# Graph attention layer with residual, layer norms and neighbour max pooling

A Trainium2 kernel in raw Bass, and a series of changes to it. Each change is traced through the code, then its result is given.

`edge_attention` packs adjacency bits with PE matmuls, and the Vector engine turns them into edge blocks of 128 positions, batch by batch, with the selection matrices `Rm` kept in a ring of `RING` slots. The Scalar engine converts the adjacency and takes the exponentials, Pool builds the constants and raises variances to the power -0.5, and PE moves values between rows and edges. `edge_max` then gathers the normalised rows for each edge, scans for the running maximum and uses `OL` to place each row's last value in its column. The engines are ordered by counting semaphores: `consts` for the Pool constants other than `ident`, `chain` through `mark`, `need` and `step` inside the Vector stream, and others for the hand-overs elsewhere. A count of edges that did not fit selects the dense `general_path` when it is above zero.

## The inputs

The reference program's inputs, by name, type and shape:

~~~text
x: float32 [4096, 128]
adj: int32 [4096, 4096]
L0_gnn_W: float32 [128, 128]
L0_gnn_a: float32 [1, 4, 64]
~~~

## The kernel

This version passes the check below. Parts that the changes do not touch are left out, as marked.

~~~python
from contextlib import ExitStack
import concourse.bass as bass
from concourse import mybir
F32 = mybir.dt.float32
I32 = mybir.dt.int32
I16 = mybir.dt.int16
BF16 = mybir.dt.bfloat16
F16 = mybir.dt.float16
ALU = mybir.AluOpType
ACT = mybir.ActivationFunctionType
AX = mybir.AxisListType.X
P = 128
ALPHA = 0.2
NEG_INF = -9000000000000000.0
EPS = 1e-05
class Chain:
    def __init__(self, eng, sem, base=0):
        self.eng, self.sem, self.base, self.n = eng, sem, base, 0
    def step(self, ins):
        self.n += 1
        ins.then_inc(self.sem, 1)
        self.eng.wait_ge(self.sem, self.base + self.n)
def general_path(nc, x, adj, W, a, out):
    N, D = x.shape
    H = a.shape[1]
    HD = a.shape[2] // 2
    T = N // P
    TG = 4
    NGRP = T // TG
    WX = D + 2 * H
    x_v = x.rearrange("(t p) d -> p t d", p=P)
    out_v = out.rearrange("(t p) d -> p t d", p=P)
    with ExitStack() as top:
        def sb(name, shape, dt=F32):
            return top.enter_context(nc.sbuf_tensor(name, shape, dt))
        ps = top.enter_context(nc.psum_tensor("ps", [P, 8, 512], F32))
# ... lines 37 to 57 left out
        def layernorm(tag, load_x):
            with ExitStack() as ctx:
                def sem(name):
                    return ctx.enter_context(nc.semaphore(f"{tag}_{name}"))
# ... lines 62 to 68 left out
                def _(sp):
                    if load_x:
                        sp.dma_start(wx[:, 0:D], W).then_inc(w_in, 16)
                        sp.dma_start(abc[:, :], a.rearrange("o h k -> o (h k)").broadcast_to([P, 2 * D])).then_inc(w_in, 16)
                        sp.dma_start(xs[:, :, :], x_v).then_inc(x_in, 16)
                @block.gpsimd
                def _(pool):
                    if load_x:
                        nc.gpsimd.memset(ident[:, :], 0.0).then_inc(id0, 1)
                        pool.wait_ge(id0, 1)
                        nc.gpsimd.affine_select(out=ident[:, :], in_=ident[:, :], compare_op=ALU.not_equal, fill=1.0,
                                                base=0, pattern=[[-1, P]], channel_multiplier=1).then_inc(id1, 1)
                G = 8
                NC_ = T // G
                @block.vector
                def _(dve):
                    ch = Chain(dve, chain)
                    if load_x:
                        dve.wait_ge(w_in, 32)
                        for k in range(2):
                            ch.step(nc.vector.tensor_tensor(
                                wa[:, :, k, :], abc[:, :].rearrange("p (h s d) -> p h s d", h=H, s=2)[:, :, k, :],
                                wx[:, 0:D].rearrange("p (h d) -> p h d", h=H), ALU.mult))
                        nc.vector.tensor_reduce(wx[:, D:D + H], wa[:, :, 1, :], AX, ALU.add).then_inc(wx_ready, 1)
                        nc.vector.tensor_reduce(wx[:, D + H:D + 2 * H], wa[:, :, 0, :], AX, ALU.add).then_inc(wx_ready, 1)
                        dve.wait_ge(wx_ready, 2)
                        nc.vector.tensor_copy(wab[:, :, :], wx[:, D:D + H].rearrange("p (h o) -> p h o", o=1).broadcast_to([P, H, P])).then_inc(wx_ready, 1)
                        dve.wait_ge(x_in, 16)
                    for c in range(NC_):
# ... lines 98 to 100 left out
                        nc.vector.tensor_tensor(hn[:, g, :], xs[:, g, :],
                                                st[:, 0, g].rearrange("p (t o) -> p t o", o=1).broadcast_to([P, G, D]),
                                                ALU.subtract).then_inc(centred, 1)
                        dve.wait_ge(sq_done, c + 1)
                        ch.step(nc.vector.tensor_reduce(st[:, 1, g], u[:, c * G * D:(c + 1) * G * D].rearrange("p (t d) -> p t d", d=D), AX, ALU.add))
                        nc.vector.tensor_scalar(st[:, 2, g], st[:, 1, g], 1.0 / D, EPS, ALU.mult, ALU.add).then_inc(var_ready, 1)
                        dve.wait_ge(std_ready, c + 1)
                        ch.step(nc.vector.reciprocal(st[:, 2, g], st[:, 3, g]))
                        nc.vector.scalar_tensor_tensor(
                            out=hn[:, g, :], in0=hn[:, g, :], scalar=0.0,
                            in1=st[:, 2, g].rearrange("p (t o) -> p t o", o=1).broadcast_to([P, G, D]),
                            op0=ALU.max, op1=ALU.mult).then_inc(h_ready, 1)
                @block.scalar
                def _(act):
# ... lines 115 to 121 left out
                    for g in range(NGRP):
                        act.wait_ge(tr_done, g + 1)
                        nc.scalar.copy(hT[:, g * 512:(g + 1) * 512], ps[:, g % 2, :]).then_inc(hT_ready, 1)
                        if load_x:
                            act.wait_ge(mm_done, g + 1)
                            nc.scalar.copy(whx[:, g * TG:g * TG + TG, :].rearrange("p (b k) w -> p b (k w)", b=2),
                                           ps[:, 2 + 2 * (g % 2):4 + 2 * (g % 2), 0:2 * WX]).then_inc(whx_ready, 1)
                    if load_x:
                        for h in range(H):
# ... lines 131 to 134 left out
                def _(pe):
# ... lines 136 to 153 left out
                    if load_x:
                        for h in range(H):
                            for c in range(N // 512):
# ... lines 157 to 159 left out
                                nc.tensor.matmul(ps[:, 6 + c % 2, :], wab[:, h, :], hT[:, c * 512:(c + 1) * 512],
                                                 start=True, stop=True).then_inc(mm_done, 1)
        def dense_attention():
            with ExitStack() as ctx:
                def sem(name):
                    return ctx.enter_context(nc.semaphore(f"g0_{name}"))
# ... lines 166 to 169 left out
                C = T // 4
                STEPS = 2 + H * 6 + 4
                @block.sync
                def _(sp):
                    with sp.Fori(0, T) as t:
                        sp.wait_ge(tile_done, t + 1)
                        sp.dma_start(adjt[:, :], adj[bass.ds(t * P, P), :]).then_inc(adj_in, 16)
                @block.vector
                def _(dve):
                    nc.vector.memset(hp[:, :], 0.0).then_inc(tile_done, 1)
                    dve.wait_ge(tile_done, 1)
                    with dve.Fori(0, T) as t:
# ... lines 182 to 185 left out
                        for h in range(H):
# ... lines 187 to 190 left out
                            ch.step(nc.vector.tensor_tensor(u[:, :], u[:, :], negm[:, :], ALU.add))
                            nc.vector.tensor_reduce(nmax[:, h:h + 1], u[:, :], AX, ALU.max, negate=True).then_inc(e_ready, 1)
                            dve.wait_ge(p_ready, t * H + h + 1)
                            ch.step(nc.vector.reciprocal(rinv[:, h:h + 1], rsum[:, h:h + 1]))
                            dve.wait_ge(acc_done, t * H + h + 1)
                            ch.step(nc.vector.tensor_scalar(hp[:, h * HD:(h + 1) * HD], ps[:, 4, 0:HD], rinv[:, h:h + 1], None, ALU.mult))
                        xt = xs[:, bass.ds(t, 1), :].rearrange("p o d -> p (o d)")
                        nc.vector.tensor_scalar(u[:, 0:D], hp[:, :], 0.0, None, ALU.min).then_inc(elu_in, 1)
                        dve.wait_ge(elu_out, t + 1)
                        ch.step(nc.vector.scalar_tensor_tensor(out=u[:, 0:D], in0=hp[:, :], scalar=0.0, in1=u[:, D:2 * D], op0=ALU.max, op1=ALU.add))
                        ch.step(nc.vector.tensor_scalar(u[:, 0:D], u[:, 0:D], -1.0, None, ALU.add))
                        ch.step(nc.vector.tensor_scalar(hp[:, :], xt, 1.0, None, ALU.mult))
                        ch.step(nc.vector.tensor_tensor(hp[:, :], hp[:, :], u[:, 0:D], ALU.add))
                        nc.vector.tensor_scalar(xt, hp[:, :], 1.0, None, ALU.mult).then_inc(tile_done, 1)
                        dve.wait_ge(tile_done, t + 2)
                @block.scalar
                def _(act):
                    with act.Fori(0, T) as t:
                        for h in range(H):
                            act.wait_ge(e_ready, t * H + h + 1)
                            nc.scalar.activation(u[:, :], u[:, :], ACT.Exp, bias=nmax[:, h:h + 1],
                                                 accum_out=rsum[:, h:h + 1]).then_inc(p_ready, 1)
                            for c in range(C):
                                n = h * C + c
                                act.wait_ge(pT_done, t * (H * C) + n + 1)
                                nc.scalar.copy(pT[:, n % 2, :], ps[:, n % 2, :]).then_inc(pT_ready, 1)
                        act.wait_ge(elu_in, t + 1)
                        nc.scalar.activation(u[:, D:2 * D], u[:, 0:D], ACT.Exp).then_inc(elu_out, 1)
# ... lines 219 to 223 left out
                            def transposes(c):
                                n = h * C + c
                                for k in range(4):
                                    last = nc.tensor.transpose(ps[:, n % 2, k * P:(k + 1) * P],
                                                               u[:, (c * 4 + k) * P:(c * 4 + k + 1) * P], ident[:, :])
                                last.then_inc(pT_done, 1)
# ... lines 230 to 242 left out
        def dense_max():
            with ExitStack() as ctx:
                def sem(name):
                    return ctx.enter_context(nc.semaphore(f"g1_{name}"))
                NB = 4
# ... lines 248 to 252 left out
                def _(sp):
                    with sp.Fori(0, N // NB) as i:
                        for b in range(NB):
                            sp.wait_ge(copied, i * NB + NB)
                            sp.dma_start(tb[:, b, :].bitcast(I32), adj[bass.ds(i * NB + b, 1), :].broadcast_to([P, N])).then_inc(mask_in[b], 16)
                    sp.wait_ge(summed, T)
                    sp.dma_start(out_v, hn[:, :, :]).then_inc(out_done, 16)
                    sp.wait_ge(out_done, 16)
                @block.vector
                def _(dve):
                    nc.vector.memset(pooled[:, 0:NB], 0.0).then_inc(copied, NB)
                    dve.wait_ge(copied, NB)
                    with dve.Fori(0, N // NB) as i:
                        for b in range(NB):
                            dve.wait_ge(mask_in[b], i * 16 + 16)
                            nc.vector.memset(pooled[:, NB:NB + 1], 0.0)
                            nc.vector.tensor_tensor_reduce(out=u[:, :], in0=hT[:, :], in1=tb[:, b, :].bitcast(I32), scale=1.0, scalar=0.0,
                                                           op0=ALU.mult, op1=ALU.max, accum_out=pooled[:, b:b + 1]).then_inc(row_done, 1)
                            dve.wait_ge(row_done, i * NB + b + 1)
                        nc.vector.tensor_scalar(outT[:, bass.ds(i * NB, NB)], pooled[:, 0:NB], 1.0, None, ALU.mult).then_inc(copied, NB)
                        dve.wait_ge(copied, i * NB + 2 * NB)
                    for t in range(T):
# ... lines 275 to 277 left out
                def _(pe):
                    pe.wait_ge(copied, N + NB)
                    for t in range(T):
                        if t >= 4:
                            pe.wait_ge(summed, t - 3)
                        nc.tensor.transpose(ps[:, t % 4, 0:P], outT[:, t * P:(t + 1) * P], ident[:, :]).then_inc(tr_done, 1)
# ... lines 284 to 287 left out
def edge_batches(tiles):
    blocks = {1: 11, 2: 9, 3: 7, 4: 7, 5: 6, 6: 6}
    def unit(t):
        b = blocks.get(t, 5 if t < 11 else 4 if t < 21 else 3)
        return (t, 0, 1, 24 if t < 4 else 16, 8 if t < 4 else 4, b)
    hubs = [(0, r, 8, 32, 4, 3) for r in range(8)]
    cuts = [1, 2, 4, 7, 11, 16, 21, 27, tiles]
    return [hubs[0:4], hubs[4:8]] + [[unit(t) for t in range(a, b)] for a, b in zip(cuts, cuts[1:])]
BITS = 8
BIG = 1e30
# ... lines 298 to 331 left out
    def whole(self, k):
        return [] if k == 0 or not 0 <= k < self.nb else [0, 1] if k == 1 else [k]
    def tiles(self, k):
        return sorted({u[0] for j in self.whole(k) for u in self.batches[j]})
def edge_path(nc, x, adj, W, a, out, top, missed):
    N, D = x.shape
    H = a.shape[1]
    HD = a.shape[2] // 2
    T = N // P
    WX = D + 2 * H
    C = N // BITS
    plan = Plan(T)
    RING = plan.ring
    NV, NB, NBT = plan.n, plan.blocks, plan.nb
    MAXB = max(g[5] for g in plan.groups)
    MW = 7
    NA = 4
    wh_table = nc.dram_tensor("wh_table", [N, WX], F32).ap()
    h1_table = nc.dram_tensor("h1_table", [N, D], F32).ap()
# ... lines 351 to 354 left out
    def sb(name, shape, dt=F32):
        return top.enter_context(nc.sbuf_tensor(name, shape, dt))
    ps = top.enter_context(nc.psum_tensor("psf", [P, 8, 512], F32))
    ident = sb("identf", [P, P])
    identb = sb("identb", [P, P], BF16)
    iota = sb("iota", [P, MAXB * P], I16)
    xs = sb("xsf", [P, T, D])
    idx = sb("idx", [P, NB], I32)
    meta = sb("meta", [P, NB, 3])
    kq = sb("kq", [P, NB])
    rowq = sb("rowq", [P, NB])
    last_q = sb("last_q", [P, NB])
    keep = sb("keep", [P, NB])
    def edge_attention():
      with ExitStack() as ctx:
        def sbl(name, shape, dt=F32):
            return ctx.enter_context(nc.sbuf_tensor(name, shape, dt))
        def sem(name):
            return ctx.enter_context(nc.semaphore(name))
        U = max(len(b) for b in plan.batches)
        XW = max(len(b) * (b[0][3] + MW) for b in plan.batches)
        SK = max(sum(u[5] for u in b) * b[0][3] for b in plan.batches)
        UK = max(len(b) * b[0][3] for b in plan.batches)
        SIZE = max(plan.size)
        adjt = sbl("adjf", [P, NA, N // 2], I32)
        adjb = sbl("adjb", [P, 2, N], BF16)
        Rm = sbl("Rm", [P, RING, P], BF16)
        OQ = sbl("OQ", [P, RING, P])
        G = sbl("G", [P, RING, WX])
        ge = sbl("ge", [P, 2, MAXB * P], BF16)
        hn = G[:, 0:T, 0:D]
        whsum = G[:, 40:44, 0:D]
        hTb = OQ[:, 0:8, :]
        whx = OQ[:, 28:28 + -(-T * WX // P), :].rearrange("p a b -> p (a b)")[:, 0:T * WX].rearrange("p (t w) -> p t w", w=WX)
        tri = sbl("tri", [P, P])
        packw = sbl("packw", [P, BITS, P], BF16)
        ones_b = sbl("ones_b", [1, P], BF16)
        cnum = sbl("cnum", [1, C], F16)
        avg = sbl("avg", [P, P])
        maskk = sbl("maskk", [P, BITS], I32)
        qpos = sbl("qpos", [P, MAXB])
        rown = sbl("rown", [P, 1])
        X = sbl("X", [P, 2, XW])
        Xb = sbl("Xb", [P, 3, XW], BF16)
        s_all = sbl("s_all", [P, T, H])
        wd = sbl("wd", [P, 2, U, 64])
        wi = sbl("wi", [P, UK], I32)
        cand = sbl("cand", [P, UK * BITS], I32)
        valid = sbl("valid", [P, 3, UK])
        endr = sbl("endr", [P, U])
        eq = sbl("eq", [P, 2, SK], BF16)
        sq = sbl("sq", [P, RING, H])
        jq = sbl("jq", [P, 5, SIZE])
        e = sbl("e", [P, RING, H])
        dq = sbl("dq", [P, RING, H])
        E2 = sbl("E2", [P, SK * H])
        em = sbl("em", [P, UK, H])
        prod = E2[:, 0:SK]
        Xr = wsel = em[:, :, :].rearrange("p k h -> p (k h)")
# ... lines 414 to 422 left out
        mn = sbl("mn", [P, U, D])
        ex = mn
        h1b = sbl("h1b", [P, 2, U, D])
        mwh = sbl("mwh", [P, D])
        stats = sbl("stats", [P, T, 6])
        agg = sbl("agg", [P, T, 2])
        veps = sbl("veps", [P, T])
        rstd = sbl("rstd", [P, T])
        half = sbl("half", [P, T])
        wx = sbl("wxf", [P, WX])
        abc = OQ[:, 24:26, :].rearrange("p a b -> p (a b)")
        wa = OQ[:, 26:28, :].rearrange("p a b -> p (a b)").rearrange("p (h s d) -> p h s d", h=H, s=2)
        w_in, x_in = sem("w_in"), [sem(f"x_in{c}") for c in range(4)]
        adj_in = [sem(f"adj_in{b}") for b in range(NA)]
        adj_bf, packed, words_used = sem("adj_bf"), sem("packed"), sem("words_used")
        consts, pchain, chain = sem("consts"), sem("pchain"), sem("chain")
        packw_ready, wx_ready = sem("packw_ready"), sem("wx_ready")
        var0_ready, rstd0_ready, c0_ready = sem("var0_ready"), sem("rstd0_ready"), sem("c0_ready")
        tr0_done, hT_ready, mm0_done, whx_ready = sem("tr0_done"), sem("hT_ready"), sem("mm0_done"), sem("whx_ready")
# ... lines 442 to 451 left out
        block = ctx.enter_context(nc.Block("edges0"))
        oq_n = [0]
        for k in range(NBT):
            oq_n.append(oq_n[-1] + -(-plan.size[k] // 8))
        gat_need, tot = [], [0, 0]
        for k in range(NBT):
            tot[k % 2] += 16 * plan.size[k]
            gat_need.append(tot[k % 2])
        POINTS = 4
        NCONST = 1 + BITS + 6 + 1
        def taken(k, j):
            if k < 0:
                return len(plan.batches[0])
            if k + 1 >= NBT:
                return plan.n
            return plan.unit0[k + 1] + len(plan.batches[k + 1]) * (j + 1) // POINTS
        def words_free(k, j):
            n = taken(k, j)
            return min(max([t for t in range(T) if plan.last[t] < n], default=-1) + 2, T - 1)
        @block.sync
        def _(sp):
            sp.dma_start(wx[:, 0:D], W).then_inc(w_in, 16)
            sp.dma_start(abc[:, :], a.rearrange("o h k -> o (h k)").broadcast_to([P, 2 * D])).then_inc(w_in, 16)
            for c in range(4):
                g = slice(c * T // 4, (c + 1) * T // 4)
                sp.dma_start(xs[:, g, :], x_v[:, g, :]).then_inc(x_in[c], 16)
            def load_adj(m):
                if m >= NA:
                    sp.wait_ge(adj_bf, m - NA + 1)
                t, c = m // 2, (m % 2) * (N // 2)
                sp.dma_start(adjt[:, m % NA, :], adj[t * P:(t + 1) * P, c:c + N // 2]).then_inc(adj_in[m % NA], 16)
# ... lines 483 to 487 left out
        def _(pool):
            ch = Chain(pool, pchain)
            ch.step(nc.gpsimd.memset(ident[:, :], 0.0))
            nc.gpsimd.affine_select(out=ident[:, :], in_=ident[:, :], compare_op=ALU.not_equal, fill=1.0,
                                    base=0, pattern=[[-1, P]], channel_multiplier=1).then_inc(ident_ready, 1)
            nc.gpsimd.memset(half[:, :], -0.5).then_inc(consts, 1)
            for k in range(BITS):
                nc.gpsimd.memset(maskk[:, k:k + 1], (1 << (9 + k)) + C - 1).then_inc(consts, 1)
            nc.gpsimd.iota(cnum[:, :], pattern=[[1, C]], base=0, channel_multiplier=0,
                           allow_small_or_imprecise_dtypes=True).then_inc(consts, 1)
            nc.gpsimd.memset(ones_b[:, :], 1.0).then_inc(consts, 1)
            nc.gpsimd.iota(qpos[:, :], pattern=[[P, MAXB]], base=0, channel_multiplier=1,
                           allow_small_or_imprecise_dtypes=True).then_inc(consts, 1)
            nc.gpsimd.iota(iota[:, :], pattern=[[1, MAXB * P]], base=0, channel_multiplier=0,
                           allow_small_or_imprecise_dtypes=True).then_inc(consts, 1)
            nc.gpsimd.iota(rown[:, :], pattern=[[0, 1]], base=1, channel_multiplier=1,
                           allow_small_or_imprecise_dtypes=True).then_inc(consts, 1)
            nc.gpsimd.memset(avg[:, :], 1.0 / N).then_inc(consts, 1)
            ch.step(nc.gpsimd.memset(tri[:, :], 1.0))
            nc.gpsimd.affine_select(out=tri[:, :], in_=tri[:, :], compare_op=ALU.is_gt, fill=0.0,
                                    base=0, pattern=[[1, P]], channel_multiplier=-1).then_inc(consts, 1)
            pool.wait_ge(consts, NCONST)
            for c in range(4):
                g = slice(c * T // 4, (c + 1) * T // 4)
                pool.wait_ge(var0_ready, c + 1)
                nc.gpsimd.tensor_tensor(rstd[:, g], veps[:, g], half[:, g], ALU.pow).then_inc(rstd0_ready, 1)
            for g in range(1, T // 4):
                pool.wait_ge(whx_ready, 4 * g + 4)
# ... lines 516 to 519 left out
            for k in range(NBT + 4):
# ... lines 521 to 530 left out
                if tl:
                    pool.wait_ge(var1_ready, tl[-1] + 1)
                    g = slice(tl[0], tl[-1] + 1)
                    nc.gpsimd.tensor_tensor(rstd[:, g], veps[:, g], half[:, g], ALU.pow).then_inc(rstd1_ready, 1)
        @block.scalar
        def _(act):
            def convert(t):
                if t >= T:
                    return
                for m in (2 * t, 2 * t + 1):
                    act.wait_ge(adj_in[m % NA], 16 * (m // NA + 1))
                    if m % 2 == 0 and t >= 2:
                        act.wait_ge(packed, t - 1)
                    c = (m % 2) * (N // 2)
                    nc.scalar.activation(adjb[:, t % 2, c:c + N // 2], adjt[:, m % NA, :], ACT.Copy,
                                         accum_out=rc[:, t, m % 2:m % 2 + 1]).then_inc(adj_bf, 1)
            def wh_out(g):
                act.wait_ge(mm0_done, g + 1)
                if g % 2 == 0:
                    act.wait_ge(rstd0_ready, g // 2 + 1)
                for k in range(4):
                    t = 4 * g + k
                    w = ps[:, 2 + 2 * (g % 2) + k // 2, (k % 2) * WX:(k % 2 + 1) * WX]
                    nc.scalar.activation(whx[:, t, :], w, ACT.Copy, scale=rstd[:, t:t + 1]).then_inc(whx_ready, 1)
            def store_wh(g):
                act.wait_ge(whx_ready, 4 * g + 4)
                act.dma_start(wh_v[:, 4 * g:4 * g + 4, :], whx[:, 4 * g:4 * g + 4, :]).then_inc(wh_stored, 16)
# ... lines 558 to 573 left out
            def convert_to(last):
                nonlocal converted
                while converted < min(last, T - 1):
                    converted += 1
                    convert(converted)
            convert_to(words_free(-1, POINTS - 1) + 2)
            for k in range(NBT + 3):
# ... lines 581 to 588 left out
                for j in plan.whole(k - 2):
                    act.wait_ge(d_ready, j + 1)
                    bl = slice(plan.at[j], plan.at[j] + plan.size[j])
                    nc.scalar.activation(G[:, bl, D:D + H], dq[:, bl, :], ACT.Exp).then_inc(p_ready, 1)
                convert_to(words_free(k, 1) + 2)
                f = k - 3
# ... lines 595 to 619 left out
        def _(pe):
            pe.wait_ge(consts, NCONST)
            def pack(t):
                if t >= T:
                    return
                pe.wait_ge(adj_bf, 2 * t + 2)
                if t >= 2:
                    pe.wait_ge(words_used, plan.last[t - 2] + 1)
                o = ps[:, t % 2, :]
                for k in range(BITS):
                    nc.tensor.matmul(o, packw[:, k, :], adjb[:, t % 2, k * C:(k + 1) * C], start=(k == 0), stop=False)
                nc.tensor.matmul(o, ones_b[:, :], cnum[:, :], start=False, stop=True).then_inc(packed, 1)
            def means():
                pe.wait_ge(summed, T // 4 - 1)
                for k in range(4):
                    last = nc.tensor.matmul(ps[:, 7, 0:D], avg[:, :], whsum[:, k, :], start=(k == 0), stop=(k == 3))
                last.then_inc(mean_done, 1)
            pe.wait_ge(ident_ready, 1)
            pe.wait_ge(wx_ready, 2)
            for g in range(T // 4 + 1):
# ... lines 640 to 656 left out
                if g == 3:
                    pe.wait_ge(consts, NCONST)
                    pe.wait_ge(packw_ready, BITS + 1)
                if g in (3, 6):
                    pack(g // 3 - 1)
# ... lines 662 to 664 left out
            def pack_to(last):
                nonlocal packs
                while packs < last:
                    packs += 1
                    pack(packs)
            for k in range(NBT + 2):
                K = plan.batches[min(k, NBT - 1)][0][3]
                if k < NBT:
                    pe.wait_ge(x_ready, k + 1)
                    nu = len(plan.batches[k])
                    Xk = X[:, k % 2, 0:nu * (K + MW)].rearrange("p (u w) -> p u w", u=nu)
                    nc.tensor.matmul(ps[:, 2, 512 - nu:512], tri[:, :], Xk[:, :, K + 1], start=True, stop=True).then_inc(off_done, 1)
                pack_to(words_free(k, 0))
                if plan.whole(k - 2):
# ... lines 679 to 734 left out
        def _(dve):
            ch = Chain(dve, chain)
            step = ch.step
            V = nc.vector
            def mark(ins):
                ch.n += 1
                ins.then_inc(chain, 1)
                return ch.n
            def need(n):
                dve.wait_ge(chain, n)
            def spread(ap, n, k):
                return ap.rearrange("p (b o) -> p b o", o=1).broadcast_to([P, n, k])
            dve.wait_ge(ident_ready, 1)
            for k in range(BITS):
                V.tensor_scalar(packw[:, k, :], ident[:, :], float(1 << (9 + k)), None, ALU.mult).then_inc(packw_ready, 1)
            V.tensor_copy(identb[:, :], ident[:, :]).then_inc(packw_ready, 1)
            dve.wait_ge(w_in, 32)
# ... lines 752 to 754 left out
            need(n)
            V.tensor_reduce(wx[:, D:D + H], wa[:, :, 1, :], AX, ALU.add).then_inc(wx_ready, 1)
            V.tensor_reduce(wx[:, D + H:D + 2 * H], wa[:, :, 0, :], AX, ALU.add).then_inc(wx_ready, 1)
            for c in range(4):
                dve.wait_ge(x_in[c], 16)
# ... lines 760 to 766 left out
                g = slice(ts[0], ts[-1] + 1)
                V.tensor_scalar(veps[:, g], agg[:, g, 1], EPS, None, ALU.add).then_inc(var0_ready, 1)
                for t in ts:
                    last = V.tensor_scalar(hn[:, t, :], xs[:, t, :], agg[:, t, 0:1], 0.0, ALU.subtract, ALU.max)
                last.then_inc(c0_ready, 1)
            dve.wait_ge(consts, NCONST)
            words_at = {}
            def take_words(k, j):
                for v in range(0 if k < 0 else taken(k, j - 1), taken(k, j)):
                    t, r, F, _, GR, _ = plan.units[v]
                    b = plan.batch_of_unit[v]
                    u = v - plan.unit0[b]
                    dve.wait_ge(packed, t + 1)
                    words = ps[:, t % 2, :].rearrange("p (m g f) -> p f g m", g=GR, f=F)
                    for g in range(GR):
                        last = V.max(wd[:, b % 2, u, g * 8:g * 8 + 8], words[:, r, g, :])
                        if g < GR - 1:
                            words_at[b] = mark(last)
                    last.then_inc(words_used, 1)
            def extract(k):
# ... lines 787 to 823 left out
                mark(V.tensor_copy(Xk[:, :, K + 2], rown[:, :].broadcast_to([P, nu])))
                V.tensor_reduce(Xk[:, :, K + 1], vk, AX, ALU.add).then_inc(x_ready, 1)
            def rows_of_edges(k):
                batch = plan.batches[k]
                nu, K = len(batch), batch[0][3]
                W_ = nu * (K + MW)
                Xk = X[:, k % 2, 0:W_].rearrange("p (u w) -> p u w", u=nu)
                t0 = batch[0][0]
                s_k = s_all[:, t0:t0 + 1, :].broadcast_to([P, nu, H]) if batch[0][2] > 1 else s_all[:, t0:t0 + nu, :]
                if k == 0:
                    dve.wait_ge(s_copied, 1)
                mark(V.tensor_copy(Xk[:, :, K + 3:K + 7], s_k))
                dve.wait_ge(off_done, k + 1)
                mark(V.tensor_copy(Xk[:, :, K], ps[:, 2, 512 - nu:512]))
                step(V.tensor_tensor(endr[:, 0:nu], ps[:, 2, 512 - nu:512], Xk[:, :, K + 1], ALU.add))
                if plan.free_after[k] >= 0:
                    dve.wait_ge(agg_done, plan.tiles(plan.free_after[k])[-1] + 1)
                Xf = X[:, k % 2, 0:W_]
                parts = [lambda: V.tensor_copy(Xb[:, 0, 0:W_], Xf),
                         lambda: V.tensor_tensor(Xr[:, 0:W_], Xf, Xb[:, 0, 0:W_], ALU.subtract),
                         lambda: V.tensor_copy(Xb[:, 1, 0:W_], Xr[:, 0:W_]),
                         lambda: V.tensor_tensor(Xb[:, 2, 0:W_], Xr[:, 0:W_], Xb[:, 1, 0:W_], ALU.subtract)]
                if k:
                    dve.wait_ge(sel_done, k)
                for p_ in parts[:3]:
                    step(p_())
                parts[3]().then_inc(xb_ready, 1)
                made, used = {}, {}
                for p0 in range(0, nu, 2):
                    pair = range(p0, min(p0 + 2, nu))
                    for u in pair:
                        B = batch[u][5]
                        if p0:
                            need(used[u - 2])
                        made[u] = mark(V.tensor_scalar(ge[:, u % 2, 0:B * P], iota[:, 0:B * P], endr[:, u:u + 1], None, ALU.is_ge))
                    for u in pair:
                        B = batch[u][5]
                        at = plan.at[k] + plan.off[k][u]
                        need(made[u])
                        ins = V.scalar_tensor_tensor(out=Rm[:, at:at + B, :].rearrange("p b q -> p (b q)"), in0=iota[:, 0:B * P],
                                                     scalar=Xk[:, u, K:K + 1], in1=ge[:, u % 2, 0:B * P],
                                                     op0=ALU.is_ge, op1=ALU.subtract)
                        if u < nu - 1:
                            used[u] = mark(ins)
                ins.then_inc(r_ready, 1)
            def edges(k):
                batch = plan.batches[k]
                nu, K, S = len(batch), batch[0][3], plan.size[k]
                bl = slice(plan.block0[k], plan.block0[k] + S)
                at = slice(plan.at[k], plan.at[k] + S)
                dve.wait_ge(sel_done, k + 1)
                sel = ps[:, 2, 0:S * (K + MW)].rearrange("p (b w) -> p b w", b=S)
                n = mark(V.tensor_copy(meta[:, bl, :], sel[:, :, K:K + 3]))
                mark(V.tensor_copy(sq[:, at, :], sel[:, :, K + 3:K + 7]))
                need(n)
                mark(V.tensor_scalar(rowq[:, bl], meta[:, bl, 2], -1.0, None, ALU.add))
                for u, unit in enumerate(batch):
                    ub = slice(plan.block0[k] + plan.off[k][u], plan.block0[k] + plan.off[k][u] + unit[5])
                    n = mark(V.tensor_tensor(kq[:, ub], qpos[:, 0:unit[5]], meta[:, ub, 0], ALU.subtract))
                need(n)
                eqk = eq[:, k % 2, 0:S * K].rearrange("p (b k) -> p b k", b=S)
                pr = prod[:, 0:S * K].rearrange("p (b k) -> p b k", b=S)
                step(V.tensor_tensor(eqk, iota[:, 0:K].rearrange("p (o k) -> p o k", o=1).broadcast_to([P, S, K]),
                                     spread(kq[:, bl], S, K), ALU.is_equal))
                step(V.tensor_tensor(pr, eqk, sel[:, :, 0:K], ALU.mult))
                step(V.tensor_reduce(jq[:, 0, 0:S], pr, AX, ALU.add))
                n = mark(V.tensor_copy(jq[:, 1, 0:S].bitcast(I32), jq[:, 0, 0:S]))
                m = mark(V.tensor_scalar(jq[:, 2, 0:S].bitcast(I32), jq[:, 0, 0:S].bitcast(I32), 23, None, ALU.logical_shift_right))
                need(n)
                step(V.tensor_scalar(jq[:, 3, 0:S].bitcast(I32), jq[:, 1, 0:S].bitcast(I32), C - 1, None, ALU.bitwise_and))
                step(V.scalar_tensor_tensor(out=jq[:, 4, 0:S], in0=jq[:, 2, 0:S].bitcast(I32), scalar=float(C),
                                            in1=jq[:, 3, 0:S].bitcast(I32), op0=ALU.mult, op1=ALU.add))
                V.tensor_scalar(idx[:, bl], jq[:, 4, 0:S], -float((127 + 9) * C), 0.0, ALU.add, ALU.max).then_inc(idx_ready, 1)
            def scores(k):
                K, S = plan.batches[k][0][3], plan.size[k]
                at = slice(plan.at[k], plan.at[k] + S)
                dve.wait_ge(gathered[k % 2], gat_need[k])
                step(V.tensor_tensor(e[:, at, :], sq[:, at, :], G[:, at, D:D + H], ALU.add))
                step(V.scalar_tensor_tensor(out=e[:, at, :], in0=e[:, at, :], scalar=ALPHA, in1=e[:, at, :], op0=ALU.mult, op1=ALU.max))
                eqk = eq[:, k % 2, 0:S * K].rearrange("p (b k o) -> p b k o", b=S, o=1).broadcast_to([P, S, K, H])
                ek = e[:, at, :].rearrange("p b (o h) -> p b o h", o=1).broadcast_to([P, S, K, H])
                V.tensor_tensor(E2[:, 0:S * K * H].rearrange("p (b k h) -> p b k h", b=S, k=K), eqk, ek, ALU.mult
                                ).then_inc(e2_ready, 1)
            def maxima(k):
# ... lines 908 to 924 left out
                step(V.tensor_copy(m_[:, :, 1, :], mm))
                V.tensor_tensor(m_[:, :, 2, :], mm, m_[:, :, 1, :], ALU.subtract).then_inc(max_ready, 1)
            def less_max(k):
                dve.wait_ge(mback_done, k)
                n0 = 0
                for j in plan.whole(k):
                    S = plan.size[j]
                    at = slice(plan.at[j], plan.at[j] + S)
                    mb_ = ps[:, 4, n0 * 12:(n0 + S) * 12].rearrange("p (b a h) -> p b h a", b=S, a=3)
                    step(V.tensor_reduce(dq[:, at, :], mb_, AX, ALU.add))
                    step(V.tensor_tensor(dq[:, at, :], e[:, at, :], dq[:, at, :], ALU.subtract))
                    V.tensor_scalar(dq[:, at, :], dq[:, at, :], 0.0, None, ALU.min).then_inc(d_ready, 1)
                    n0 += S
            def weigh(k):
                for j in plan.whole(k):
                    dve.wait_ge(p_ready, j + 1)
                    for u, unit in enumerate(plan.batches[j]):
                        at = plan.at[j] + plan.off[j][u]
                        bl = slice(at, at + unit[5])
                        g = G[:, bl, 0:D].rearrange("p b (h d) -> p b h d", h=H)
                        last = V.tensor_tensor(g, g, G[:, bl, D:D + H].rearrange("p b (h o) -> p b h o", o=1).broadcast_to(
                            [P, unit[5], H, HD]), ALU.mult)
                        if k > 1 or (j == 1 and u == len(plan.batches[1]) - 1):
                            last.then_inc(g_ready, 1)
            def finish(k):
# ... lines 950 to 959 left out
                V.tensor_tensor(hp[:, 0:nt, :].rearrange("p t (h d) -> p t h d", h=H),
                                ag[:, 0:nt, 0:D].rearrange("p t (h d) -> p t h d", h=H),
                                den[:, 0:nt, :].rearrange("p t (h o) -> p t h o", o=1).broadcast_to([P, nt, H, HD]),
                                ALU.mult).then_inc(ag_used, 1)
                dve.wait_ge(ag_used, k)
                for j, t in enumerate(tl):
                    n = mark(V.scalar_tensor_tensor(out=hp[:, j, :], in0=mwh[:, :], scalar=none[:, t:t + 1], in1=hp[:, j, :],
                                                    op0=ALU.mult, op1=ALU.add))
                need(n)
                V.tensor_scalar(mn[:, 0:nt, :], hp[:, 0:nt, :], 0.0, None, ALU.min).then_inc(elu_in, 1)
            def finish_rest(k):
                tl = plan.tiles(k)
                nt = len(tl)
                g = slice(tl[0], tl[-1] + 1)
                dve.wait_ge(elu_out, k)
                flat = lambda ap: ap.rearrange("p t d -> p (t d)")
                step(V.scalar_tensor_tensor(out=flat(hp[:, 0:nt, :]), in0=flat(hp[:, 0:nt, :]), scalar=0.0, in1=flat(ex[:, 0:nt, :]),
                                            op0=ALU.max, op1=ALU.add))
                step(V.scalar_tensor_tensor(out=flat(xs[:, g, :]), in0=flat(hp[:, 0:nt, :]), scalar=-1.0, in1=flat(xs[:, g, :]),
                                            op0=ALU.add, op1=ALU.add))
                for t in tl:
                    n = mark(V.bn_stats(stats[:, t, :], xs[:, t, :]))
                need(n)
                for t in tl:
                    n = mark(V.bn_aggr(agg[:, t, :], stats[:, t, :]))
                need(n)
                V.tensor_scalar(veps[:, g], agg[:, g, 1], EPS, None, ALU.add).then_inc(var1_ready, nt)
                if k >= 3:
                    dve.wait_ge(h1_stored[k % 2], 16 * ((k - 1) // 2))
                for j, t in enumerate(tl):
                    last = V.tensor_scalar(h1b[:, k % 2, j, :], xs[:, t, :], agg[:, t, 0:1], 0.0, ALU.subtract, ALU.max)
                last.then_inc(c1_ready, 1)
# ... lines 992 to 1006 left out
                    edges(k)
                take_words(k, 2)
                if plan.whole(k - 2):
                    weigh(k - 2)
                if 0 <= k - 1 < NBT:
                    scores(k - 1)
                take_words(k, 3)
                if plan.tiles(k - 3):
                    finish_rest(k - 3)
            step(V.tensor_scalar(last_q[:, :], rowq[:, :], 0.0, None, ALU.is_ge))
            step(V.tensor_reduce(missed[:, 0:1], last_q[:, :], AX, ALU.add))
            step(V.tensor_reduce(missed[:, 1:2], rc[:, :, :].rearrange("p t c -> p (t c)"), AX, ALU.add))
            step(V.tensor_tensor(missed[:, 2:3], missed[:, 1:2], missed[:, 0:1], ALU.subtract))
            step(V.tensor_scalar(keep[:, :], kq[:, :], 0.0, None, ALU.is_gt))
            step(V.tensor_scalar(last_q[:, :], meta[:, :, 1], -1.0, None, ALU.add))
            step(V.tensor_tensor(last_q[:, :], last_q[:, :], kq[:, :], ALU.is_equal))
    def edge_max():
      with ExitStack() as ctx:
        def sbl(name, shape, dt=F32):
            return ctx.enter_context(nc.sbuf_tensor(name, shape, dt))
        def sem(name):
            return ctx.enter_context(nc.semaphore(name))
        NG = 12
# ... lines 1030 to 1035 left out
        S = sbl("S", [P, 5, P])
        Sb = sbl("Sb", [P, 4, P])
        OL = sbl("OL", [P, 6, P])
# ... lines 1039 to 1046 left out
        LASTB = {plan.unit_block0[i] + plan.groups[i][5] - 1: i for i in range(NV)}
        FIRSTB = {plan.unit_block0[i]: i for i in range(NV)}
        @block.gpsimd
        def _(pool):
            for n in range(NB):
                if n >= NG:
                    pool.wait_ge(tr_done, n - NG + 1)
                pool.indirect_dma_start(G1[:, n % NG, :], None, h1_table,
                                        bass.IndirectOffsetOnAxis(ap=idx[:, n:n + 1], axis=0)).then_inc(found[n % NG], 16)
# ... lines 1056 to 1075 left out
        def _(pe):
            pe.wait_ge(ones_ready, 2)
            nc.tensor.matmul(ps[:, 6, 0:1], onesf[:, :], missed[:, 2:3], start=True, stop=True).then_inc(miss_done, 1)
            for n in range(NB + 5):
                if n < NB:
# ... lines 1081 to 1108 left out
        def _(dve):
            V = nc.vector
# ... lines 1111 to 1115 left out
            for n in range(NB + 7):
                if n < NB:
                    dve.wait_ge(fl_ready, n + 1)
                    dve.wait_ge(tr_done, n + 1)
                    if n >= 5:
                        dve.wait_ge(back_done, n - 4)
                    if n:
                        dve.wait_ge(scan_done, n)
                    start = 0.0 if n in FIRSTB else S[:, (n - 1) % 5, P - 1:P]
                    V.tensor_tensor_scan(S[:, n % 5, :], Fl[:, n % 3, :], ps[:, 1 + n % 2, 0:P], start, ALU.mult, ALU.max
                                         ).then_inc(scan_done, 1)
                    if n >= 6:
                        dve.wait_ge(pool_done, n - 5)
                    V.tensor_scalar(OL[:, n % 6, :], iota[:, 0:P], rowq[:, n:n + 1], last_q[:, n:n + 1], ALU.is_equal, ALU.mult
                                    ).then_inc(ol_ready, 1)
                m = n - 6
                if m in LASTB:
                    i = LASTB[m]
                    t, r, F, K, GR, B = plan.groups[i]
                    dve.wait_ge(pool_done, m + 1)
                    o = ps[:, 5 + i % 2, 0:P]
                    if F > 1:
                        if r == 0:
# ... lines 1139 to 1150 left out
        def _(sp):
            for t in range(T):
                sp.wait_ge(pool_used, plan.last[t] + 1)
                sp.wait_ge(out_ready, t + 1)
                sp.dma_start(out_v[:, t, :], rows_out[:, t, :]).then_inc(stored, 16)
            sp.wait_ge(stored, 16 * T)
    edge_attention()
    edge_max()
def gnn_kernel(nc, x, adj, W, a, out):
    with ExitStack() as kept:
        missed = kept.enter_context(nc.sbuf_tensor("missed", [P, 4], F32))
        with ExitStack() as top:
            edge_path(nc, x, adj, W, a, out, top, missed)
        gap = nc.values_load(missed[0:1, 3:4].bitcast(I32), min_val=0, max_val=1 << 24)
        with nc.If(gap > 0):
            general_path(nc, x, adj, W, a, out)
_INS = ['x', 'adj', 'L0_gnn_W', 'L0_gnn_a']
_OUTS = [((4096, 128), 'float32')]
def kernel(**inputs):
# ... lines 1170 to 1175 left out
    for name in _INS:
        a = _np.ascontiguousarray(inputs[name])
        arrays[f"in_{name}_dram"] = a
        args.append(nc.dram_tensor(f"in_{name}_dram", a.shape, _mybir.dt.from_np(a.dtype), kind="ExternalInput").ap())
    for i, (shape, dtype) in enumerate(_OUTS):
        dt = _mybir.dt.from_np(_np.dtype(dtype))
        args.append(nc.dram_tensor(f"out_{i}_dram", shape, dt, kind="ExternalOutput").ap())
# ... lines 1183 to 1187 left out
~~~

## The check

Each version is built for the chip and then run in the instruction-level simulator with its race detector on. The run must end, and the outputs must be finite and agree with the reference within bounds. A version can fail by a data race (a PSUM bank conflict among them), a semaphore race, a deadlock, NaN or inf, wrong values, a read of memory that it has not written, or a refusal by the build. The simulator fills memory that was never written with NaN and refuses most reads of bytes that still belong to an earlier tile.

## Change 1, to the kernel above

This one passes the check and is taken as given; a later change starts from it.

~~~diff
--- before.py
+++ after.py
@@ -362,7 +362,6 @@
     idx = sb("idx", [P, NB], I32)
     meta = sb("meta", [P, NB, 3])
     kq = sb("kq", [P, NB])
-    rowq = sb("rowq", [P, NB])
     last_q = sb("last_q", [P, NB])
     keep = sb("keep", [P, NB])
     def edge_attention():
@@ -381,7 +380,8 @@
         Rm = sbl("Rm", [P, RING, P], BF16)
         OQ = sbl("OQ", [P, RING, P])
         G = sbl("G", [P, RING, WX])
-        ge = sbl("ge", [P, 2, MAXB * P], BF16)
+        near = sbl("near", [P, 2, MAXB * P], I16)
+        slots = sbl("slots", [P, 32], I16)
         hn = G[:, 0:T, 0:D]
         whsum = G[:, 40:44, 0:D]
         hTb = OQ[:, 0:8, :]
@@ -401,7 +401,8 @@
         wi = sbl("wi", [P, UK], I32)
         cand = sbl("cand", [P, UK * BITS], I32)
         valid = sbl("valid", [P, 3, UK])
-        endr = sbl("endr", [P, U])
+        some = sbl("some", [P, U])
+        ends = sbl("ends", [P, 2, U])
         eq = sbl("eq", [P, 2, SK], BF16)
         sq = sbl("sq", [P, RING, H])
         jq = sbl("jq", [P, 5, SIZE])
@@ -458,7 +459,7 @@
             tot[k % 2] += 16 * plan.size[k]
             gat_need.append(tot[k % 2])
         POINTS = 4
-        NCONST = 1 + BITS + 6 + 1
+        NCONST = 1 + BITS + 7 + 1
         def taken(k, j):
             if k < 0:
                 return len(plan.batches[0])
@@ -498,7 +499,9 @@
             nc.gpsimd.memset(ones_b[:, :], 1.0).then_inc(consts, 1)
             nc.gpsimd.iota(qpos[:, :], pattern=[[P, MAXB]], base=0, channel_multiplier=1,
                            allow_small_or_imprecise_dtypes=True).then_inc(consts, 1)
-            nc.gpsimd.iota(iota[:, :], pattern=[[1, MAXB * P]], base=0, channel_multiplier=0,
+            nc.gpsimd.iota(iota[:, :], pattern=[[1, MAXB * P]], base=1, channel_multiplier=0,
+                           allow_small_or_imprecise_dtypes=True).then_inc(consts, 1)
+            nc.gpsimd.iota(slots[:, :], pattern=[[1, 32]], base=0, channel_multiplier=0,
                            allow_small_or_imprecise_dtypes=True).then_inc(consts, 1)
             nc.gpsimd.iota(rown[:, :], pattern=[[0, 1]], base=1, channel_multiplier=1,
                            allow_small_or_imprecise_dtypes=True).then_inc(consts, 1)
@@ -835,7 +838,13 @@
                 mark(V.tensor_copy(Xk[:, :, K + 3:K + 7], s_k))
                 dve.wait_ge(off_done, k + 1)
                 mark(V.tensor_copy(Xk[:, :, K], ps[:, 2, 512 - nu:512]))
-                step(V.tensor_tensor(endr[:, 0:nu], ps[:, 2, 512 - nu:512], Xk[:, :, K + 1], ALU.add))
+                n = mark(V.tensor_scalar(some[:, 0:nu], Xk[:, :, K + 1], 1.0, None, ALU.min))
+                mark(V.tensor_tensor(ends[:, 1, 0:nu], ps[:, 2, 512 - nu:512], Xk[:, :, K + 1], ALU.add))
+                need(n)
+                mark(V.scalar_tensor_tensor(out=ends[:, 0, 0:nu], in0=ps[:, 2, 512 - nu:512], scalar=1.0, in1=some[:, 0:nu],
+                                            op0=ALU.add, op1=ALU.mult))
+                need(n + 1)
+                step(V.tensor_tensor(ends[:, 1, 0:nu], ends[:, 1, 0:nu], some[:, 0:nu], ALU.mult))
                 if plan.free_after[k] >= 0:
                     dve.wait_ge(agg_done, plan.tiles(plan.free_after[k])[-1] + 1)
                 Xf = X[:, k % 2, 0:W_]
@@ -855,14 +864,14 @@
                         B = batch[u][5]
                         if p0:
                             need(used[u - 2])
-                        made[u] = mark(V.tensor_scalar(ge[:, u % 2, 0:B * P], iota[:, 0:B * P], endr[:, u:u + 1], None, ALU.is_ge))
+                        made[u] = mark(V.tensor_scalar(near[:, u % 2, 0:B * P], iota[:, 0:B * P], ends[:, 0, u:u + 1], ends[:, 1, u:u + 1],
+                                                        ALU.max, ALU.min))
                     for u in pair:
                         B = batch[u][5]
                         at = plan.at[k] + plan.off[k][u]
                         need(made[u])
-                        ins = V.scalar_tensor_tensor(out=Rm[:, at:at + B, :].rearrange("p b q -> p (b q)"), in0=iota[:, 0:B * P],
-                                                     scalar=Xk[:, u, K:K + 1], in1=ge[:, u % 2, 0:B * P],
-                                                     op0=ALU.is_ge, op1=ALU.subtract)
+                        ins = V.tensor_tensor(Rm[:, at:at + B, :].rearrange("p b q -> p (b q)"), near[:, u % 2, 0:B * P],
+                                              iota[:, 0:B * P], ALU.is_equal)
                         if u < nu - 1:
                             used[u] = mark(ins)
                 ins.then_inc(r_ready, 1)
@@ -876,14 +885,13 @@
                 n = mark(V.tensor_copy(meta[:, bl, :], sel[:, :, K:K + 3]))
                 mark(V.tensor_copy(sq[:, at, :], sel[:, :, K + 3:K + 7]))
                 need(n)
-                mark(V.tensor_scalar(rowq[:, bl], meta[:, bl, 2], -1.0, None, ALU.add))
                 for u, unit in enumerate(batch):
                     ub = slice(plan.block0[k] + plan.off[k][u], plan.block0[k] + plan.off[k][u] + unit[5])
                     n = mark(V.tensor_tensor(kq[:, ub], qpos[:, 0:unit[5]], meta[:, ub, 0], ALU.subtract))
                 need(n)
                 eqk = eq[:, k % 2, 0:S * K].rearrange("p (b k) -> p b k", b=S)
                 pr = prod[:, 0:S * K].rearrange("p (b k) -> p b k", b=S)
-                step(V.tensor_tensor(eqk, iota[:, 0:K].rearrange("p (o k) -> p o k", o=1).broadcast_to([P, S, K]),
+                step(V.tensor_tensor(eqk, slots[:, 0:K].rearrange("p (o k) -> p o k", o=1).broadcast_to([P, S, K]),
                                      spread(kq[:, bl], S, K), ALU.is_equal))
                 step(V.tensor_tensor(pr, eqk, sel[:, :, 0:K], ALU.mult))
                 step(V.tensor_reduce(jq[:, 0, 0:S], pr, AX, ALU.add))
@@ -1013,7 +1021,7 @@
                 take_words(k, 3)
                 if plan.tiles(k - 3):
                     finish_rest(k - 3)
-            step(V.tensor_scalar(last_q[:, :], rowq[:, :], 0.0, None, ALU.is_ge))
+            step(V.tensor_scalar(last_q[:, :], meta[:, :, 2], 0.0, None, ALU.is_gt))
             step(V.tensor_reduce(missed[:, 0:1], last_q[:, :], AX, ALU.add))
             step(V.tensor_reduce(missed[:, 1:2], rc[:, :, :].rearrange("p t c -> p (t c)"), AX, ALU.add))
             step(V.tensor_tensor(missed[:, 2:3], missed[:, 1:2], missed[:, 0:1], ALU.subtract))
@@ -1126,7 +1134,7 @@
                                          ).then_inc(scan_done, 1)
                     if n >= 6:
                         dve.wait_ge(pool_done, n - 5)
-                    V.tensor_scalar(OL[:, n % 6, :], iota[:, 0:P], rowq[:, n:n + 1], last_q[:, n:n + 1], ALU.is_equal, ALU.mult
+                    V.tensor_scalar(OL[:, n % 6, :], iota[:, 0:P], meta[:, n, 2:3], last_q[:, n:n + 1], ALU.is_equal, ALU.mult
                                     ).then_inc(ol_ready, 1)
                 m = n - 6
                 if m in LASTB:
~~~

## Change 2, on top of change 1

This one passes the check and is taken as given; some later changes start from it.

~~~diff
--- before.py
+++ after.py
@@ -430,7 +430,7 @@
         veps = sbl("veps", [P, T])
         rstd = sbl("rstd", [P, T])
         half = sbl("half", [P, T])
-        wx = sbl("wxf", [P, WX])
+        wx = OQ[:, 62:64, :].rearrange("p a b -> p (a b)")[:, 0:WX]
         abc = OQ[:, 24:26, :].rearrange("p a b -> p (a b)")
         wa = OQ[:, 26:28, :].rearrange("p a b -> p (a b)").rearrange("p (h s d) -> p h s d", h=H, s=2)
         w_in, x_in = sem("w_in"), [sem(f"x_in{c}") for c in range(4)]
~~~

## Change 3, on top of change 2

~~~diff
--- before.py
+++ after.py
@@ -362,6 +362,7 @@
     idx = sb("idx", [P, NB], I32)
     meta = sb("meta", [P, NB, 3])
     kq = sb("kq", [P, NB])
+    rowq = sb("rowq", [P, NB])
     last_q = sb("last_q", [P, NB])
     keep = sb("keep", [P, NB])
     def edge_attention():
@@ -885,6 +886,7 @@
                 n = mark(V.tensor_copy(meta[:, bl, :], sel[:, :, K:K + 3]))
                 mark(V.tensor_copy(sq[:, at, :], sel[:, :, K + 3:K + 7]))
                 need(n)
+                mark(V.tensor_scalar(rowq[:, bl], meta[:, bl, 2], -1.0, None, ALU.add))
                 for u, unit in enumerate(batch):
                     ub = slice(plan.block0[k] + plan.off[k][u], plan.block0[k] + plan.off[k][u] + unit[5])
                     n = mark(V.tensor_tensor(kq[:, ub], qpos[:, 0:unit[5]], meta[:, ub, 0], ALU.subtract))
@@ -1021,7 +1023,7 @@
                 take_words(k, 3)
                 if plan.tiles(k - 3):
                     finish_rest(k - 3)
-            step(V.tensor_scalar(last_q[:, :], meta[:, :, 2], 0.0, None, ALU.is_gt))
+            step(V.tensor_scalar(last_q[:, :], rowq[:, :], 0.0, None, ALU.is_ge))
             step(V.tensor_reduce(missed[:, 0:1], last_q[:, :], AX, ALU.add))
             step(V.tensor_reduce(missed[:, 1:2], rc[:, :, :].rearrange("p t c -> p (t c)"), AX, ALU.add))
             step(V.tensor_tensor(missed[:, 2:3], missed[:, 1:2], missed[:, 0:1], ALU.subtract))
~~~

The change brings back `rowq` as `meta[:, bl, 2]` minus one and takes the first `last_q` test from it, while `OL` still compares `meta` with `iota`. Two things are to be checked: whether every block of `rowq` is written and complete before the `last_q` step reads it, and whether the added `mark` leaves each `need(n)` in `edges` covering its producers.

In `edges` the new instruction writes `rowq[:, bl]`, the same `bl` that the `meta` copy fills just above it. The version it starts from read `meta[:, :, 2]` over all blocks in the same `last_q` step, so `rowq` covers as many. The `need(n)` after the `kq` loop waits for the newest number handed out. `chain` reaches it only when every earlier mark has landed, `rowq` included, and that precedes the `last_q` step. Since `meta` holds 0 or a row number from 1, `rowq >= 0` and `meta > 0` select the same entries, and `OL` still matches `meta` with `iota` from 1.

`mark` raises `ch.n` by one and attaches one increment, so later numbers and increments move together. The first `need(n)` precedes the added line and still covers the `meta` copy that it reads; the second takes `n` from the last `kq` mark.

Space suffices too: against the kernel above, `slots`, `some` and `ends` add 136 bytes a partition, while `endr` (24) and the separate `wx` (544) are gone.

Verdict: it passes the check.

Result: the version passed the check.

## Change 4, to the kernel above

~~~diff
--- before.py
+++ after.py
@@ -1013,7 +1013,7 @@
                 take_words(k, 3)
                 if plan.tiles(k - 3):
                     finish_rest(k - 3)
-            step(V.tensor_scalar(last_q[:, :], rowq[:, :], 0.0, None, ALU.is_ge))
+            step(V.tensor_scalar(last_q[:, :], meta[:, :, 2], 0.0, None, ALU.is_gt))
             step(V.tensor_reduce(missed[:, 0:1], last_q[:, :], AX, ALU.add))
             step(V.tensor_reduce(missed[:, 1:2], rc[:, :, :].rearrange("p t c -> p (t c)"), AX, ALU.add))
             step(V.tensor_tensor(missed[:, 2:3], missed[:, 1:2], missed[:, 0:1], ALU.subtract))
@@ -1126,7 +1126,7 @@
                                          ).then_inc(scan_done, 1)
                     if n >= 6:
                         dve.wait_ge(pool_done, n - 5)
-                    V.tensor_scalar(OL[:, n % 6, :], iota[:, 0:P], rowq[:, n:n + 1], last_q[:, n:n + 1], ALU.is_equal, ALU.mult
+                    V.tensor_scalar(OL[:, n % 6, :], iota[:, 0:P], meta[:, n, 2:3], last_q[:, n:n + 1], ALU.is_equal, ALU.mult
                                     ).then_inc(ol_ready, 1)
                 m = n - 6
                 if m in LASTB:
~~~

The change makes the first `last_q` test and the `OL` comparison read `meta[:, :, 2]` in place of `rowq`, which is still computed. Two things are to be checked: whether `meta[:, n, 2:3]` and `iota[:, 0:P]` number rows from the same base, and whether `is_gt` zero on `meta` selects the same entries as `is_ge` zero on `rowq`.

`rown` is built by an `iota` with `base=1` and `channel_multiplier=1`, so partition p holds p + 1. `Xk[:, :, K + 2]` takes a copy, and `edges` copies `sel[:, :, K:K + 3]` into `meta`, so `meta[:, n, 2:3]` is the row number plus one at an edge position. `iota` in this kernel has `base=0`, so `iota[:, 0:P]` runs from 0 to 127. `rowq` subtracted the one; the new `OL` line does not. The 1 for the last edge of row r therefore falls in column r + 1, and for row 127 the value 128 matches no column. The maximum of any other row is placed in the next row of its tile.

Row numbers are integers and an unfilled position holds 0, so `meta > 0` and `rowq >= 0` select the same entries. The sum in `missed[:, 0:1]` is unchanged, and this test gives `gnn_kernel` no new cause to enter `general_path`.

All reads are of written, completed data, so nothing stops the run. The output simply carries maxima belonging to neighbouring rows.

Verdict: it gives wrong values.

Result: the version gave wrong values.

~~~text
output 0 (4096, 128): relative error 5.676e-01 (under 2e-2 is asked for); farthest at (1498, 91): 4.72667121887207 for 0.4429188370704651
~~~

## Change 5, on top of change 2

~~~diff
--- before.py
+++ after.py
@@ -362,6 +362,7 @@
     idx = sb("idx", [P, NB], I32)
     meta = sb("meta", [P, NB, 3])
     kq = sb("kq", [P, NB])
+    rowq = sb("rowq", [P, NB])
     last_q = sb("last_q", [P, NB])
     keep = sb("keep", [P, NB])
     def edge_attention():
@@ -1021,7 +1022,7 @@
                 take_words(k, 3)
                 if plan.tiles(k - 3):
                     finish_rest(k - 3)
-            step(V.tensor_scalar(last_q[:, :], meta[:, :, 2], 0.0, None, ALU.is_gt))
+            step(V.tensor_scalar(last_q[:, :], rowq[:, :], 0.0, None, ALU.is_ge))
             step(V.tensor_reduce(missed[:, 0:1], last_q[:, :], AX, ALU.add))
             step(V.tensor_reduce(missed[:, 1:2], rc[:, :, :].rearrange("p t c -> p (t c)"), AX, ALU.add))
             step(V.tensor_tensor(missed[:, 2:3], missed[:, 1:2], missed[:, 0:1], ALU.subtract))
@@ -1134,7 +1135,7 @@
                                          ).then_inc(scan_done, 1)
                     if n >= 6:
                         dve.wait_ge(pool_done, n - 5)
-                    V.tensor_scalar(OL[:, n % 6, :], iota[:, 0:P], meta[:, n, 2:3], last_q[:, n:n + 1], ALU.is_equal, ALU.mult
+                    V.tensor_scalar(OL[:, n % 6, :], iota[:, 0:P], rowq[:, n:n + 1], last_q[:, n:n + 1], ALU.is_equal, ALU.mult
                                     ).then_inc(ol_ready, 1)
                 m = n - 6
                 if m in LASTB:
~~~

The change declares `rowq` again and reads it in the first `last_q` test and in the `OL` comparison, in place of `meta[:, :, 2]`. Two things are to be checked: whether every block of `rowq` is written before those reads, and whether the values in `rowq` number rows from the same base as `iota`, which starts at 1.

The version it starts from has no buffer called `rowq`, so every line that names it must be in this diff. The diff has three: the declaration `rowq = sb("rowq", [P, NB])`, the first `last_q` test and the `OL` comparison. The declaration only reserves space, and the other two pass `rowq` as an input. `edges` writes `meta[:, bl, :]` and `kq[:, ub]` as in that version and gives `rowq` no value.

Vector meets `V.tensor_scalar(last_q[:, :], rowq[:, :], 0.0, None, ALU.is_ge)` after its batch loop, and this reads all `NB` columns of `rowq` without one having been written. The simulator stops at this read. The `OL` line has the same fault but belongs to `edge_max()`, which follows `edge_attention()`, so the `last_q` step is met first.

The question of the base does not arise, because `rowq` holds no row numbers to compare with `iota`. On a chip the harm would be real as well: the edge count in `missed` and the column choice in `OL` would come from bytes that no line had written as `rowq`.

Verdict: it reads memory that it has not written, or goes out of bounds.

Result: the version read memory that it had not written, or went out of bounds.

~~~text
RuntimeError: Attempt to read data for sbuf tensor rowq (id: 14) accessed memory that's uninitialized
~~~
